# A change to a kernel

A Trainium2 kernel in raw Bass. Each change is traced through the code before it is run; then its result is given, and at the end why.

## The inputs

From the reference program:

~~~python
kernel_name = 'mk_flamingo_gated_d1_seqx_r4_7e94e8'
~~~

The reference program's inputs, by name, type and shape:

~~~text
x: float32 [4, 512, 512]
ctx_1024: float32 [4, 512, 256]
g_xattn: float32 [1]
g_ffn: float32 [1]
L0_xattn_Wq: float32 [128, 256]
L0_xattn_bq: float32 [128]
L0_xattn_Wk: float32 [128, 256]
L0_xattn_bk: float32 [128]
L0_ffn_gate_w: float32 [1408, 512]
L0_ffn_up_w: float32 [1408, 512]
L0_ffn_down_w: float32 [512, 1408]
L0_ffn_gate_s: float32 [1408]
L0_ffn_up_s: float32 [1408]
L0_ffn_down_s: float32 [512]
~~~

## The kernel

This version passes the check below.

~~~python
import concourse.bass as bass
from concourse import mybir
from concourse.alu_op_type import AluOpType as ALU
from contextlib import ExitStack
P = 128
B, S, C, D, F = 4, 512, 256, 128, 1408
T = S // P
CT = C // P
NU = F // P
GU = 2 * T * P
UW = GU + S
ROWS = 512.0
HIDDEN = 1.0 / 8.0
TINY = 1e-30
EPS = 1e-5
HI, LO = 0, 1
Q, K = 0, 1
GATE, UP = 0, 1
WARM_UP = 8
DMA = 16
RAW = 2
CTX = 3
AHEAD = 3
EVENTS = [("unit", 1), ("unit", 2), ("unit", 3), ("unit", 4), ("unit", 5), ("turn", (0, 1)),
          ("unit", 6), ("turn", (2,)), ("unit", 7), ("turn", (3,)), ("unit", 8), ("unit", 9), ("unit", 10),
          ("unit", NU)]
LAST_EVENTS = [e for e in EVENTS if e[0] == "unit" and e[1] < NU]
NE = len(EVENTS)
NTURN = sum(e[0] == "turn" for e in EVENTS)
HALVES = (slice(0, S // 2), slice(S // 2, S))
NOUT = B - 1 + T + 1
STATS_AFTER, NORM_AFTER, SHIFT_AFTER = 2, 4, 7
FLAG_BATCH, FLAG_TURN = 1, (2,)
def flamingo_kernel(nc, x, xT, ctxT, wqk, consts, wu, down_s, out):
    f32, f32r, f16, i32 = mybir.dt.float32, mybir.dt.float32r, mybir.dt.float16, mybir.dt.int32
    ACT = mybir.ActivationFunctionType
    AX = mybir.AxisListType
    ds = bass.ds
    with ExitStack() as stack:
        def sb(name, shape, dt=f32):
            return stack.enter_context(nc.sbuf_tensor(name, shape, dt))
        def sem(name):
            return stack.enter_context(nc.semaphore(name))
        X = sb("X", [P, B * T, S])
        W16 = sb("W16", [P, NU, UW], f16)
        wraw = sb("wraw", [P, RAW, UW])
        xs = sb("xs", [P, 2, T, S], f32r)
        rows16 = sb("rows16", [P, 2, 2, T, S], f16)
        hid16 = sb("hid16", [P, 2, T, S], f16)
        qk_mem = sb("qk_mem", [P, 2 * 2 * 2 * S], f32r)
        csp1 = sb("csp1", [P, 2, CT, S], f32r)
        wqs = sb("wqs", [P, 2, 2, CT, P], f32r)
        mixT = sb("mixT", [P, 2, T, S], f32r)
        work = sb("work", [P, T, S])
        xraw = sb("xraw", [P, T, S])
        xn = sb("xn", [P, T, S])
        craw = sb("craw", [P, CTX, CT, S])
        dsb = sb("dsb", [P, S])
        ident = sb("ident", [P, P])
        ones = sb("ones", [P, P])
        prod = sb("prod", [P, 2, NU])
        prod_sum = sb("prod_sum", [P, 1])
        bound = sb("bound", [P, 4])
        half = sb("half", [P, T])
        small = sb("small", [P, 2 + 2 + 2 * NU])
        tg = sb("tg", [P, 2])
        usc = sb("usc", [P, 2, NU])
        st = sb("st", [P, T, 6])
        mv = sb("mv", [P, T, 2])
        ve = sb("ve", [P, T])
        rs = sb("rs", [P, T])
        st2 = sb("st2", [P, T, 6])
        mv2 = sb("mv2", [P, T, 2])
        ve2 = sb("ve2", [P, T])
        rs2 = sb("rs2", [P, T])
        nb2 = sb("nb2", [P, T])
        s1 = sb("s1", [P, B * T])
        nb = sb("nb", [P, B * T])
        nmax = sb("nmax", [P, T])
        rsum = sb("rsum", [P, T])
        rinv = sb("rinv", [P, T])
        odd = sb("odd", [P, NU])
        oddp = sb("oddp", [P, 1])
        flag = sb("flag", [1, 1], i32)
        csp = [mixT[:, :, 0:CT, :], csp1]
        qks = [qk_mem[:, q * 2048:(q + 1) * 2048].rearrange("p (a m s) -> p a m s", a=2, m=2) for q in range(2)]
        wqraw = work[:, 0, :]
        hid = work[:, 2:4, :]
        silu_out = craw[:, 0:2, 0, :]
        bias, g2 = small[:, 0:2], small[:, 2:4]
        scales = small[:, 4:].rearrange("p (m u) -> p m u", m=2)
        scaled = xraw
        g_hi, g_lo = qk_mem[:, 0:UW], qk_mem[:, UW:2 * UW]
        def fl(ap):
            return ap.bitcast(f32)
        sc = stack.enter_context(nc.psum_tensor("sc", [P, T, S], f32))
        slot = stack.enter_context(nc.psum_tensor("slot", [P, T, S], f32))
        wqk_in, small_in, xt_in, dsb_in = (sem(n) for n in ("wqk_in", "small_in", "xt_in", "dsb_in"))
        ctx_in = [sem(f"ctx_in{b}") for b in range(B)]
        ctx0_half_in, ctx0_half_hi, ctx0_half_lo = (sem(n) for n in ("ctx0_half_in", "ctx0_half_hi", "ctx0_half_lo"))
        x_in = [sem(f"x_in{b}") for b in range(B)]
        w_in = [sem(f"w_in{q}") for q in range(RAW)]
        const_set, ident_set, ident_ready, tanh_ready = (sem(n) for n in (
            "const_set", "ident_set", "ident_ready", "tanh_ready"))
        wqk_hi, wqk_lo, ctx_hi = sem("wqk_hi"), sem("wqk_lo"), sem("ctx_hi")
        ctx_lo = [sem(f"ctx_lo{b}") for b in range(B)]
        proj_done, qk_hi, qk_lo = sem("proj_done"), sem("qk_hi"), sem("qk_lo")
        score_done, max_ready, exp_done, inv_ready, attn_ready = (sem(n) for n in (
            "score_done", "max_ready", "exp_done", "inv_ready", "attn_ready"))
        turned, turned_hi, turned_lo = sem("turned"), sem("turned_hi"), sem("turned_lo")
        xt_hi, xt_lo = sem("xt_hi"), sem("xt_lo")
        stats_raw, stats_ready, var_ready, rstd_ready, s1_ready, scale_ready = (sem(n) for n in (
            "stats_raw", "stats_ready", "var_ready", "rstd_ready", "s1_ready", "scale_ready"))
        mix_done, shifted, x1_added = sem("mix_done"), sem("shifted"), sem("x1_added")
        w_hi, w_checked, odd_summed, odd_total, flag_ready, dsb_ready, usc_ready = (sem(n) for n in (
            "w_hi", "w_checked", "odd_summed", "odd_total", "flag_ready", "dsb_ready", "usc_ready"))
        prods, prods_summed, bound_total, bound_kept, bound_inv, bound_ready = (sem(n) for n in (
            "prods", "prods_summed", "bound_total", "bound_kept", "bound_inv", "bound_ready"))
        stats2_raw, stats2_ready, var2_ready, rstd2_ready, shift2_ready, normed = (sem(n) for n in (
            "stats2_raw", "stats2_ready", "var2_ready", "rstd2_ready", "shift2_ready", "normed"))
        turned2, first_hi, first_lo = sem("turned2"), sem("first_hi"), sem("first_lo")
        slot_ready, slot_free, silu_done, hid_hi, hid_lo, next_hi = (sem(n) for n in (
            "slot_ready", "slot_free", "silu_done", "hid_hi", "hid_lo", "next_hi"))
        bank_done, part_done, part_scaled, part_ready, half_scaled, out_free, y_ready, y_last, y_out = (sem(n) for n in (
            "bank_done", "part_done", "part_scaled", "part_ready", "half_scaled", "out_free", "y_ready", "y_last", "y_out"))
        g_raw, g_whi, g_wlo, g_stats, g_agg, g_var, g_rstd, g_norm, g_turned, g_thi, g_tlo = (sem(n) for n in (
            "g_raw", "g_whi", "g_wlo", "g_stats", "g_agg", "g_var", "g_rstd", "g_norm", "g_turned", "g_thi", "g_tlo"))
        g_gu, g_silu, g_hid, g_hhi, g_hlo, g_down, g_scaled, g_added, g_out = (sem(n) for n in (
            "g_gu", "g_silu", "g_hid", "g_hhi", "g_hlo", "g_down", "g_scaled", "g_added", "g_out"))
        block = stack.enter_context(nc.Block())
        def by_weights(eng, general, fast):
            eng.wait_ge(flag_ready, 1)
            some = eng.value_load(flag[0:1, 0:1], min_val=0, max_val=1)
            with eng.If(some > 0):
                general()
            with eng.Else():
                fast()
        def events(b):
            for j, (kind, what) in enumerate(LAST_EVENTS if b == B - 1 else EVENTS):
                yield kind, what, b * NE + 1 + j, (1 + j) % 2
        def proj_out(b, m):
            return sc[:, m, :] if b == B - 1 else slot[:, (2, 0, 2)[b] + m, :]
        def gate_up_weight(i, m, k):
            return W16[:, i, (m * T + k) * P:(m * T + k + 1) * P]
        def down_weight(i):
            return W16[:, i, GU:UW]
        @block.sync
        def _(sp):
            def load_weights(u):
                if u >= RAW:
                    sp.wait_ge(w_checked, u - RAW + 1)
                sp.dma_start(wraw[:, u % RAW, :], wu[u]).then_inc(w_in[u % RAW], DMA)
            def load_xt(b):
                if b > 0:
                    sp.wait_ge(xt_lo, b * T)
                sp.dma_start(xraw[:, :, :].rearrange("p k l -> p (k l)"), xT[b]).then_inc(xt_in, DMA)
            def load_x(b):
                sp.dma_start(X[:, b * T:(b + 1) * T, :].rearrange("p t n -> p (t n)"), x[b]).then_inc(x_in[b], DMA)
            def load_context(b):
                if b == CTX:
                    sp.wait_ge(ctx_lo[0], 1)
                sp.dma_start(craw[:, b % CTX, :, :].rearrange("p c s -> p (c s)"), ctxT[b]).then_inc(ctx_in[b], DMA)
            sp.dma_start(wqraw, wqk).then_inc(wqk_in, DMA)
            sp.dma_start(small[:, :], consts).then_inc(small_in, DMA)
            load_context(1)
            load_context(2)
            load_xt(0)
            load_x(0)
            load_context(3)
            load_x(1)
            sp.dma_start(dsb[:, :], down_s.partition_broadcast(P)).then_inc(dsb_in, DMA)
            load_xt(1)
            load_weights(0)
            load_weights(1)
            load_x(2)
            load_x(3)
            load_xt(2)
            load_xt(3)
            for u in range(2, NU):
                load_weights(u)
            for b in range(B - 1):
                sp.wait_ge(y_ready, (b + 1) * T)
                sp.dma_start(out[b], scaled[:, :, :].rearrange("p t n -> p (t n)")).then_inc(y_out, DMA)
            def last_out():
                b = B - 1
                for t in (0, 1):
                    sp.wait_ge(y_ready, b * T + t + 1)
                    sp.dma_start(out[b][:, t * S:(t + 1) * S], scaled[:, t, :]).then_inc(y_out, DMA)
                sp.wait_ge(y_last, 1)
                sp.dma_start(out[b][:, 2 * S:3 * S], scaled[:, 2, :]).then_inc(y_out, DMA)
                for n, half in enumerate(HALVES):
                    sp.wait_ge(y_last, n + 2)
                    sp.dma_start(out[b][:, (T - 1) * S + half.start:(T - 1) * S + half.stop],
                                 scaled[:, T - 1, half]).then_inc(y_out, DMA)
            def general():
                last_out()
                sp.wait_ge(y_out, NOUT * DMA)
                with sp.Fori(0, B) as b:
                    for i in range(NU):
                        if i == 0:
                            sp.wait_ge(g_norm, b + 1)
                        else:
                            sp.wait_ge(g_wlo, b * NU + i)
                        sp.dma_start(wraw[:, 0, :], wu[i]).then_inc(g_raw, DMA)
                    sp.wait_ge(g_added, b + 1)
                    sp.dma_start(out[ds(b, 1)].rearrange("o p f -> (o p) f"),
                                 scaled[:, :, :].rearrange("p t n -> p (t n)")).then_inc(g_out, DMA)
                sp.wait_ge(g_out, B * DMA)
            def fast():
                last_out()
                sp.wait_ge(y_out, NOUT * DMA)
            by_weights(sp, general, fast)
        @block.tensor
        def _(pe):
            MM = nc.tensor.matmul
            def project(b, maps=(Q, K)):
                w, ctx = wqs, csp[b % 2]
                if b == 0:
                    pe.wait_ge(ctx0_half_hi, 1)
                else:
                    pe.wait_ge(ctx_hi, b + 1)
                if b == 2:
                    pe.wait_ge(qk_lo, 2)
                if b == B - 1:
                    pe.wait_ge(exp_done, T + 2)
                for m in maps:
                    steps = [(HI, HI, 0), (LO, HI, 0), (HI, HI, 1), (LO, HI, 1), (HI, LO, 0), (HI, LO, 1)]
                    for n, (wp, cp, c) in enumerate(steps):
                        if b == 0 and m == Q and (wp, n) == (LO, 1):
                            pe.wait_ge(wqk_lo, 1)
                        if b == 0 and m == Q and n == 2:
                            pe.wait_ge(ctx_hi, 1)
                        if b == 0 and m == Q and n == 4:
                            pe.wait_ge(ctx0_half_lo, 1)
                        if m == Q and n == (5 if b == 0 else 4):
                            pe.wait_ge(ctx_lo[b], 1)
                        last = MM(proj_out(b, m), w[:, wp, m, c, :], ctx[:, cp, c, :],
                                  start=(n == 0), stop=(n == len(steps) - 1))
                    last.then_inc(proj_done, 1)
            def scores(b):
                qk = qks[b % 2]
                pe.wait_ge(qk_hi, 2 * b + 2)
                pe.wait_ge(qk_lo, 2 * b + 2)
                if b == 2:
                    pe.wait_ge(qk_lo, 2 * B)
                for t in range(T):
                    if b > 0:
                        pe.wait_ge(exp_done, (b - 1) * T + t + 1)
                    if b == 2 and t == 2:
                        pe.wait_ge(bound_kept, 1)
                    q = slice(t * P, (t + 1) * P)
                    MM(sc[:, t, :], qk[:, HI, Q, q], qk[:, HI, K, :], start=True, stop=False)
                    MM(sc[:, t, :], qk[:, LO, Q, q], qk[:, HI, K, :], start=False, stop=False)
                    MM(sc[:, t, :], qk[:, HI, Q, q], qk[:, LO, K, :], start=False, stop=True).then_inc(score_done, 1)
            def turn(bank, src, k):
                for t in range(T):
                    last = nc.tensor.transpose(bank[:, t * P:(t + 1) * P], src[:, t, k * P:(k + 1) * P], ident[:, :])
                return last
            def turn_attention(b, h):
                pe.wait_ge(attn_ready, (b + 1) * T)
                if b == 0:
                    pe.wait_ge(qk_lo, 4 + 2 * h)
                else:
                    pe.wait_ge(x1_added, (b - 1) * T + 2 * h + 2)
                turn(slot[:, 2 * h, :], work, 2 * h)
                turn(slot[:, 2 * h + 1, :], work, 2 * h + 1).then_inc(turned, 1)
            def mix(b, tiles):
                for h in range(2):
                    steps = [(k, xp, HI) for k in (2 * h, 2 * h + 1) for xp in (HI, LO)] + [(k, HI, LO) for k in (2 * h, 2 * h + 1)]
                    for t in tiles:
                        if t == 0:
                            pe.wait_ge((turned_lo, turned_hi)[h], 2 * b + 1 + h)
                        if h == 0:
                            pe.wait_ge(xt_lo, b * T + t + 1)
                        for n, (k, xp, ap) in enumerate(steps):
                            if t == 0 and h == 1 and n == 4:
                                pe.wait_ge(turned_lo, 2 * b + 2)
                            last = MM(slot[:, t, :], xs[:, xp, k, t * P:(t + 1) * P], mixT[:, ap, k, :],
                                      start=(h == 0 and n == 0), stop=(h == 1 and n == len(steps) - 1))
                        if h == 1:
                            last.then_inc(mix_done, 1)
            def gate_up(b, i, s):
                pe.wait_ge(w_hi, i % NU + 1)
                buf = (b + 1 + i // NU) % 2
                for m in (GATE, UP):
                    for k in range(T):
                        for ap in (HI, LO):
                            last = MM(sc[:, 2 * s + m, :], gate_up_weight(i % NU, m, k), rows16[:, buf, ap, k, :],
                                      start=(k == 0 and ap == HI), stop=(k == T - 1 and ap == LO))
                last.then_inc(slot_ready, 1)
            def down_step(i, t, hp, stop):
                return MM(slot[:, t, :], hid16[:, hp, i % T, t * P:(t + 1) * P], down_weight(i),
                          start=(i == 0 and hp == HI), stop=(i == stop and hp == LO))
            def down(b, i):
                pe.wait_ge(hid_lo, b * NU + i + 1)
                for t in range(T):
                    if i == 0 and b == 0:
                        pe.wait_ge(x1_added, (B - 1) * T + t + 1)
                    if i == 0 and b > 0:
                        pe.wait_ge(out_free, (b - 1) * T + t + 1)
                    final = NU - 4 if (b, t) == (B - 1, T - 1) else NU - 1
                    for hp in (HI, LO):
                        last = down_step(i, t, hp, final)
                    if i == final:
                        last.then_inc(bank_done if i == NU - 1 else part_done, 1)
            def downs_after(b, i):
                if b < B - 1 or i < NU - 3:
                    return [i - 1]
                return {NU - 3: [], NU - 2: [], NU - 1: [NU - 4]}[i]
            def last_downs(b):
                a, y, z = NU - 3, NU - 2, NU - 1
                order = [(0, a), (0, y), (1, a), (0, z), (1, y), (1, z), (2, a), (2, y), (2, z)]
                waited = 0
                for t, i in order:
                    if i > waited:
                        pe.wait_ge(hid_lo, b * NU + i + 1)
                        waited = i
                    for hp in (HI, LO):
                        last = down_step(i, t, hp, z)
                    if i == z:
                        last.then_inc(bank_done, 1)
                for n, half in enumerate(HALVES):
                    for i in (a, y, z):
                        for hp in (HI, LO):
                            last = MM(sc[:, 2 + n, half], hid16[:, hp, i % T, (T - 1) * P:T * P], down_weight(i)[:, half],
                                      start=(i == a and hp == HI), stop=(i == z and hp == LO))
                    last.then_inc(bank_done, 1)
            pe.wait_ge(ident_ready, 2)
            for n in range(WARM_UP):
                MM(sc[:, 0, 0:P], ident[:, :], ident[:, :], start=True, stop=True)
            pe.wait_ge(wqk_hi, 1)
            project(0)
            project(1, (Q,))
            scores(0)
            project(1, (K,))
            project(2)
            for b in range(B):
                turn_attention(b, 0)
                if b < B - 1:
                    scores(b + 1)
                else:
                    pe.wait_ge(first_hi, 2)
                    pe.wait_ge(first_lo, 2)
                    gate_up(0, 0, 0)
                turn_attention(b, 1)
                mix(b, (0, 1))
                if b == 0:
                    project(3)
                mix(b, (2,))
                if b == 0:
                    pe.wait_ge(prods_summed, 1)
                    pe.wait_ge(exp_done, T + 3)
                    MM(sc[:, 2, 0:1], ones[:, :], prod_sum[:, 0:1], start=True, stop=True).then_inc(bound_total, 1)
                if b == 2:
                    pe.wait_ge(exp_done, B * T)
                    pe.wait_ge(normed, T)
                    for k in range(T):
                        last = turn(sc[:, k, :], xn, k)
                        if k % 2:
                            last.then_inc(turned2, 1)
                mix(b, (3,))
            for b in range(B):
                for kind, what, e, s in events(b):
                    if e >= 2:
                        pe.wait_ge(slot_free, e - 1)
                    if kind == "unit":
                        if what == NU:
                            pe.wait_ge(next_hi, (b + 1) * NTURN)
                        gate_up(b, what, s)
                        for i in downs_after(b, what):
                            down(b, i)
                    else:
                        for n, k in enumerate(what):
                            if k == 0:
                                pe.wait_ge(normed, (b + 2) * T)
                            last = turn(sc[:, 2 * s + n, :], xn, k)
                        last.then_inc(slot_ready, 1)
                        if b == FLAG_BATCH and what == FLAG_TURN:
                            pe.wait_ge(odd_summed, 1)
                            MM(sc[0:1, 2 * s + 1, 0:1], oddp[:, 0:1], ones[:, 0:1], start=True, stop=True).then_inc(odd_total, 1)
            last_downs(B - 1)
            def general():
                with pe.Fori(0, B) as b:
                    pe.wait_ge(g_norm, b + 1)
                    for k in range(T):
                        last = turn(sc[:, k, :], xn, k)
                    last.then_inc(g_turned, 1)
                    pe.wait_ge(g_tlo, b + 1)
                    for i in range(NU):
                        pe.wait_ge(g_wlo, b * NU + i + 1)
                        for m in (GATE, UP):
                            for k in range(T):
                                w = slice((m * T + k) * P, (m * T + k + 1) * P)
                                MM(sc[:, m, :], g_hi[:, w], xs[:, HI, k, :], start=(k == 0), stop=False)
                                MM(sc[:, m, :], g_hi[:, w], xs[:, LO, k, :], start=False, stop=False)
                                last = MM(sc[:, m, :], g_lo[:, w], xs[:, HI, k, :], start=False, stop=(k == T - 1))
                        last.then_inc(g_gu, 1)
                        pe.wait_ge(g_hlo, b * NU + i + 1)
                        for t in range(T):
                            h = slice(t * P, (t + 1) * P)
                            MM(slot[:, t, :], mixT[:, HI, 0, h], g_hi[:, GU:UW], start=(i == 0), stop=False)
                            MM(slot[:, t, :], mixT[:, LO, 0, h], g_hi[:, GU:UW], start=False, stop=False)
                            last = MM(slot[:, t, :], mixT[:, HI, 0, h], g_lo[:, GU:UW], start=False, stop=(i == NU - 1))
                        last.then_inc(g_down, 1)
            def fast():
                pe.nop()
            by_weights(pe, general, fast)
        @block.scalar
        def _(act):
            A = nc.scalar.activation
            def context_hi(b):
                act.wait_ge(ctx_in[b], DMA)
                if b > 1:
                    act.wait_ge(proj_done, 2 * (b - 1))
                A(csp[b % 2][:, HI, :, :], craw[:, b % CTX, :, :], ACT.Copy).then_inc(ctx_hi, 1)
            def project_hi(b, m):
                act.wait_ge(proj_done, 2 * b + m + 1)
                if b > 1:
                    act.wait_ge(score_done, (b - 1) * T)
                A(qks[b % 2][:, HI, m, :], proj_out(b, m), ACT.Identity, bias=bias[:, m:m + 1]).then_inc(qk_hi, 1)
            def exp(b, t):
                act.wait_ge(max_ready, b * T + t + 1)
                A(work[:, t, :], sc[:, t, :], ACT.Exp, bias=nmax[:, t:t + 1],
                  accum_out=rsum[:, t:t + 1]).then_inc(exp_done, 1)
            def divide(b, t):
                act.wait_ge(inv_ready, b * T + t + 1)
                A(work[:, t, :], work[:, t, :], ACT.Copy, scale=rinv[:, t:t + 1]).then_inc(attn_ready, 1)
            def turned_hi_half(b, h):
                k = 2 * h
                act.wait_ge(turned, 2 * b + h + 1)
                A(mixT[:, HI, k:k + 2, :], slot[:, k:k + 2, :], ACT.Copy).then_inc(turned_hi, 1)
            def x_hi(b, t):
                if t == 0:
                    act.wait_ge(xt_in, (b + 1) * DMA)
                if b > 0:
                    act.wait_ge(mix_done, (b - 1) * T + t + 1)
                cols = slice(t * P, (t + 1) * P)
                A(xs[:, HI, :, cols], xraw[:, :, cols], ACT.Copy).then_inc(xt_hi, 1)
            def weights_hi(u):
                act.wait_ge(w_in[u % RAW], (u // RAW + 1) * DMA)
                A(W16[:, u, :], wraw[:, u % RAW, :], ACT.Sign).then_inc(w_hi, 1)
            def norm(b):
                act.wait_ge(shift2_ready, b + 1)
                if b == 1:
                    act.wait_ge(turned2, 2)
                for t in range(T):
                    A(xn[:, t, :], X[:, b * T + t, :], ACT.Identity, bias=nb2[:, t:t + 1], scale=rs2[:, t:t + 1]).then_inc(normed, 1)
            def shift(b, t):
                act.wait_ge(scale_ready, b + 1)
                act.wait_ge(normed, b * T + t + 1)
                row = X[:, b * T + t, :]
                A(row, row, ACT.Identity, bias=nb[:, b * T + t:b * T + t + 1]).then_inc(shifted, 1)
            for c in range(CT):
                act.dma_start(craw[:, 0, c, :], ctxT[0][:, c * S:(c + 1) * S]).then_inc((ctx0_half_in, ctx_in[0])[c], DMA)
            act.wait_ge(wqk_in, DMA)
            A(wqs[:, HI, :, :, :].rearrange("p m c d -> p (m c d)"), wqraw, ACT.Copy).then_inc(wqk_hi, 1)
            act.wait_ge(ctx_in[0], DMA)
            A(csp[0][:, HI, 1, :], craw[:, 0, 1, :], ACT.Copy).then_inc(ctx_hi, 1)
            context_hi(1)
            act.wait_ge(small_in, DMA)
            project_hi(0, Q)
            project_hi(0, K)
            A(tg[:, :], g2, ACT.Tanh).then_inc(tanh_ready, 1)
            context_hi(2)
            project_hi(1, Q)
            for t in range(T):
                exp(0, t)
            project_hi(1, K)
            divide(0, 3)
            project_hi(2, Q)
            x_hi(0, 0)
            project_hi(2, K)
            x_hi(0, 1)
            for b in range(B - 1):
                turned_hi_half(b, 0)
                if b == 0:
                    x_hi(0, 2)
                    x_hi(0, 3)
                    context_hi(3)
                turned_hi_half(b, 1)
                for t in range(T):
                    exp(b + 1, t)
                if b == 2:
                    norm(0)
                if b > 0:
                    x_hi(b + 1, 0)
                for t in range(T):
                    divide(b + 1, t)
                if b == 0:
                    project_hi(3, Q)
                    project_hi(3, K)
                    x_hi(1, 0)
                x_hi(b + 1, 1)
                if b == 2:
                    weights_hi(0)
                x_hi(b + 1, 2)
                if b == 2:
                    for h in range(2):
                        act.wait_ge(turned2, h + 1)
                        A(rows16[:, 1, HI, 2 * h:2 * h + 2, :], sc[:, 2 * h:2 * h + 2, :], ACT.Copy, scale=ROWS).then_inc(first_hi, 1)
                x_hi(b + 1, 3)
            b = B - 1
            turned_hi_half(b, 0)
            weights_hi(1)
            turned_hi_half(b, 1)
            def silu(e, u, s):
                act.wait_ge(slot_ready, e + 1)
                A(silu_out[:, s, :], sc[:, 2 * s + GATE, :], ACT.Silu, scale=usc[:, GATE, u % NU:u % NU + 1]).then_inc(silu_done, 1)
            def hidden_hi(e, u, n):
                act.wait_ge(slot_free, e + 1)
                A(hid16[:, HI, (u % NU) % T, :], hid[:, n % 2, :], ACT.Copy).then_inc(hid_hi, 1)
            act.wait_ge(usc_ready, 2)
            silu(0, 0, 0)
            norm(1)
            weights_hi(2)
            act.wait_ge(mix_done, B * T)
            hidden_hi(0, 0, 0)
            weights_hi(3)
            for b in range(B):
                for kind, what, e, s in events(b):
                    if kind == "unit":
                        silu(e, what, s)
                        hidden_hi(e, what, b * NU + what)
                        if b == 0 and what + AHEAD < NU:
                            weights_hi(what + AHEAD)
                        if what == NORM_AFTER and 0 < b < B - 1:
                            norm(b + 1)
                        if SHIFT_AFTER <= what < SHIFT_AFTER + T:
                            shift(b, what - SHIFT_AFTER)
                    else:
                        act.wait_ge(slot_ready, e + 1)
                        k, n = what[0], len(what)
                        A(rows16[:, b % 2, HI, k:k + n, :], sc[:, 2 * s:2 * s + n, :], ACT.Copy, scale=ROWS).then_inc(next_hi, 1)
            def general():
                with act.Fori(0, B) as b:
                    act.wait_ge(g_turned, b + 1)
                    A(xs[:, HI, :, :], sc[:, :, :], ACT.Copy, scale=ROWS).then_inc(g_thi, 1)
                    for i in range(NU):
                        act.wait_ge(g_raw, b * (NU * DMA) + (i + 1) * DMA)
                        if i > 0:
                            act.wait_ge(g_down, b * NU + i)
                        A(g_hi, wraw[:, 0, :], ACT.Copy).then_inc(g_whi, 1)
                        act.wait_ge(g_gu, b * NU + i + 1)
                        A(silu_out[:, 0, :], sc[:, GATE, :], ACT.Silu, scale=usc[:, GATE, i:i + 1]).then_inc(g_silu, 1)
                        act.wait_ge(g_hid, b * NU + i + 1)
                        A(mixT[:, HI, 0, :], hid[:, 0, :], ACT.Copy).then_inc(g_hhi, 1)
            def fast():
                act.nop()
            by_weights(act, general, fast)
        @block.vector
        def _(dve):
            V = nc.vector
            def context_lo(b):
                dve.wait_ge(ctx_hi, b + 1)
                V.tensor_tensor(csp[b][:, LO, :, :], craw[:, b, :, :], fl(csp[b][:, HI, :, :]),
                                ALU.subtract).then_inc(ctx_lo[b], 1)
            def project_lo(b, m):
                dve.wait_ge(qk_hi, 2 * b + m + 1)
                V.scalar_tensor_tensor(out=qks[b % 2][:, LO, m, :], in0=proj_out(b, m), scalar=bias[:, m:m + 1],
                                       in1=fl(qks[b % 2][:, HI, m, :]), op0=ALU.add, op1=ALU.subtract).then_inc(qk_lo, 1)
            def row_max(b, t):
                dve.wait_ge(score_done, b * T + t + 1)
                V.tensor_reduce(nmax[:, t:t + 1], sc[:, t, :], AX.X, ALU.max, negate=True).then_inc(max_ready, 1)
            def inverse_sums(b, t, n):
                dve.wait_ge(exp_done, b * T + t + n)
                V.reciprocal(rinv[:, t:t + n], rsum[:, t:t + n]).then_inc(inv_ready, n)
            def divide(b, t):
                dve.wait_ge(inv_ready, b * T + t + 1)
                V.tensor_scalar(work[:, t, :], work[:, t, :], rinv[:, t:t + 1], None, ALU.mult).then_inc(attn_ready, 1)
            def row_stats(b, tiles):
                dve.wait_ge(x_in[b], DMA)
                for t in tiles:
                    V.bn_stats(st[:, t, :], X[:, b * T + t, :]).then_inc(stats_raw, 1)
            def mean_scale(b):
                dve.wait_ge(stats_raw, (b + 1) * T)
                for t in range(T):
                    V.bn_aggr(mv[:, t, :], st[:, t, :]).then_inc(stats_ready, 1)
                dve.wait_ge(stats_ready, (b + 1) * T)
                V.tensor_scalar(ve[:, :], mv[:, :, 1], EPS, None, ALU.add).then_inc(var_ready, 1)
            def mix_scale(b):
                dve.wait_ge(tanh_ready, 1)
                dve.wait_ge(rstd_ready, b + 1)
                r = slice(b * T, (b + 1) * T)
                V.tensor_scalar(s1[:, r], rs[:, :], tg[:, 0:1], None, ALU.mult).then_inc(s1_ready, 1)
                dve.wait_ge(s1_ready, b + 1)
                V.scalar_tensor_tensor(out=nb[:, r], in0=mv[:, :, 0], scalar=-1.0, in1=s1[:, r],
                                       op0=ALU.mult, op1=ALU.mult).then_inc(scale_ready, 1)
            def turned_lo_half(b, h):
                k = 2 * h
                dve.wait_ge(turned_hi, 2 * b + h + 1)
                V.tensor_tensor(mixT[:, LO, k:k + 2, :], slot[:, k:k + 2, :], fl(mixT[:, HI, k:k + 2, :]),
                                ALU.subtract).then_inc(turned_lo, 1)
            def x1(b, t):
                dve.wait_ge(mix_done, b * T + t + 1)
                row = X[:, b * T + t, :]
                V.scalar_tensor_tensor(out=row, in0=slot[:, t, :], scalar=s1[:, b * T + t:b * T + t + 1],
                                       in1=row, op0=ALU.mult, op1=ALU.add).then_inc(x1_added, 1)
            def row_stats2(b):
                dve.wait_ge(x1_added, (b + 1) * T)
                for t in range(T):
                    V.bn_stats(st2[:, t, :], X[:, b * T + t, :]).then_inc(stats2_raw, 1)
            def variance2(b):
                dve.wait_ge(stats2_raw, (b + 1) * T)
                for t in range(T):
                    V.bn_aggr(mv2[:, t, :], st2[:, t, :]).then_inc(stats2_ready, 1)
                dve.wait_ge(stats2_ready, (b + 1) * T)
                V.tensor_scalar(ve2[:, :], mv2[:, :, 1], EPS, None, ALU.add).then_inc(var2_ready, 1)
            def shift2(b):
                dve.wait_ge(rstd2_ready, b + 1)
                V.scalar_tensor_tensor(out=nb2[:, :], in0=mv2[:, :, 0], scalar=-1.0, in1=rs2[:, :],
                                       op0=ALU.mult, op1=ALU.mult).then_inc(shift2_ready, 1)
            def weights_check(u):
                dve.wait_ge(w_hi, u + 1)
                raw = wraw[:, u % RAW, :]
                V.scalar_tensor_tensor(out=raw, in0=raw, scalar=1.0, in1=W16[:, u, :],
                                       op0=ALU.mult, op1=ALU.not_equal, accum_out=odd[:, u:u + 1]).then_inc(w_checked, 1)
            dve.wait_ge(ctx0_half_in, DMA)
            V.tensor_copy(csp[0][:, HI, 0, :], craw[:, 0, 0, :]).then_inc(ctx0_half_hi, 1)
            dve.wait_ge(wqk_hi, 1)
            V.tensor_tensor(wqs[:, LO, :, :, :].rearrange("p m c d -> p (m c d)"), wqraw,
                            fl(wqs[:, HI, :, :, :].rearrange("p m c d -> p (m c d)")), ALU.subtract).then_inc(wqk_lo, 1)
            for c in range(CT):
                dve.wait_ge((ctx0_half_hi, ctx_hi)[c], 1)
                V.tensor_tensor(csp[0][:, LO, c, :], craw[:, 0, c, :], fl(csp[0][:, HI, c, :]),
                                ALU.subtract).then_inc((ctx0_half_lo, ctx_lo[0])[c], 1)
            context_lo(1)
            dve.wait_ge(small_in, DMA)
            project_lo(0, Q)
            project_lo(0, K)
            project_lo(1, Q)
            for t in range(T):
                row_max(0, t)
            inverse_sums(0, 0, 2)
            divide(0, 0)
            inverse_sums(0, 2, 2)
            divide(0, 1)
            project_lo(1, K)
            divide(0, 2)
            project_lo(2, Q)
            project_lo(2, K)
            for b in range(B - 1):
                turned_lo_half(b, 0)
                if b == 2:
                    shift2(0)
                for t in range(T):
                    row_max(b + 1, t)
                turned_lo_half(b, 1)
                if b == 0:
                    row_stats(0, range(T))
                    mean_scale(0)
                inverse_sums(b + 1, 0, 2)
                row_stats(b + 1, (0,))
                inverse_sums(b + 1, 2, 2)
                if b == 0:
                    mix_scale(0)
                    V.tensor_tensor(prod[:, 0, :], scales[:, GATE, :], scales[:, UP, :], ALU.mult).then_inc(prods, 1)
                    dve.wait_ge(prods, 1)
                    V.scalar_tensor_tensor(out=prod[:, 1, :], in0=prod[:, 0, :], scalar=1.0, in1=prod[:, 0, :],
                                           op0=ALU.mult, op1=ALU.mult, accum_out=prod_sum[:, 0:1]).then_inc(prods_summed, 1)
                x1(b, 0)
                row_stats(b + 1, (1, 2))
                x1(b, 1)
                if b == 0:
                    project_lo(3, Q)
                    project_lo(3, K)
                row_stats(b + 1, (3,))
                mean_scale(b + 1)
                if b == 1:
                    row_stats2(0)
                x1(b, 2)
                if b == 0:
                    dve.wait_ge(bound_total, 1)
                    V.tensor_scalar(bound[:, 0:1], sc[:, 2, 0:1], TINY, None, ALU.max).then_inc(bound_kept, 1)
                if b < 2:
                    mix_scale(b + 1)
                if b == 1:
                    variance2(0)
                if b == 2:
                    for h in range(2):
                        dve.wait_ge(first_hi, h + 1)
                        V.scalar_tensor_tensor(out=rows16[:, 1, LO, 2 * h:2 * h + 2, :], in0=sc[:, 2 * h:2 * h + 2, :], scalar=ROWS,
                                               in1=rows16[:, 1, HI, 2 * h:2 * h + 2, :],
                                               op0=ALU.mult, op1=ALU.subtract).then_inc(first_lo, 1)
                    mix_scale(b + 1)
                x1(b, 3)
            turned_lo_half(B - 1, 0)
            dve.wait_ge(bound_inv, 1)
            V.tensor_scalar(usc[:, GATE, :], scales[:, GATE, :], 1.0 / ROWS, None, ALU.mult).then_inc(usc_ready, 1)
            V.tensor_scalar(usc[:, UP, :], scales[:, UP, :], bound[:, 1:2], HIDDEN / ROWS, ALU.mult, ALU.mult).then_inc(usc_ready, 1)
            V.reciprocal(bound[:, 2:3], bound[:, 1:2]).then_inc(bound_ready, 1)
            dve.wait_ge(bound_ready, 1)
            V.tensor_scalar(bound[:, 3:4], bound[:, 2:3], tg[:, 1:2], 1.0 / HIDDEN, ALU.mult, ALU.mult).then_inc(bound_ready, 1)
            row_stats2(1)
            variance2(1)
            turned_lo_half(B - 1, 1)
            shift2(1)
            weights_check(0)
            dve.wait_ge(dsb_in, DMA)
            dve.wait_ge(bound_ready, 2)
            V.tensor_scalar(dsb[:, :], dsb[:, :], bound[:, 3:4], None, ALU.mult).then_inc(dsb_ready, 1)
            def hidden(e, u, s, n):
                dve.wait_ge(silu_done, n + 1)
                V.scalar_tensor_tensor(out=hid[:, n % 2, :], in0=sc[:, 2 * s + UP, :], scalar=usc[:, UP, u % NU:u % NU + 1],
                                       in1=silu_out[:, s, :], op0=ALU.mult, op1=ALU.mult).then_inc(slot_free, 1)
            def hidden_lo(u, n):
                dve.wait_ge(hid_hi, n + 1)
                V.tensor_tensor(hid16[:, LO, (u % NU) % T, :], hid[:, n % 2, :], hid16[:, HI, (u % NU) % T, :],
                                ALU.subtract).then_inc(hid_lo, 1)
            dve.wait_ge(usc_ready, 2)
            hidden(0, 0, 0, 0)
            x1(B - 1, 0)
            weights_check(1)
            x1(B - 1, 1)
            weights_check(2)
            x1(B - 1, 2)
            hidden_lo(0, 0)
            x1(B - 1, 3)
            weights_check(3)
            for b in range(B):
                last = b == B - 1
                turns = 0
                for kind, what, e, s in events(b):
                    n = b * NU + what if kind == "unit" else 0
                    if kind == "unit":
                        if n >= 2:
                            dve.wait_ge(hid_lo, n - 1)
                        hidden(e, what, s, n)
                        hidden_lo(what, n)
                        if b == 0 and what + AHEAD < NU:
                            weights_check(what + AHEAD)
                        if b == 0 and what == NU - 1:
                            dve.wait_ge(w_checked, NU)
                            V.reduce_sum(oddp[:, :], odd[:, :], AX.X).then_inc(odd_summed, 1)
                        if what == STATS_AFTER and 0 < b < B - 1:
                            row_stats2(b + 1)
                        if what == STATS_AFTER + 1 and 0 < b < B - 1:
                            variance2(b + 1)
                        if what == NORM_AFTER and 0 < b < B - 1:
                            shift2(b + 1)
                    else:
                        turns += 1
                        if b == FLAG_BATCH and what == FLAG_TURN:
                            dve.wait_ge(odd_total, 1)
                            V.tensor_scalar(flag[:, :], sc[0:1, 2 * s + 1, 0:1], 0.0, None, ALU.is_gt).then_inc(flag_ready, 1)
                        dve.wait_ge(next_hi, b * NTURN + turns)
                        k, n = what[0], len(what)
                        V.scalar_tensor_tensor(out=rows16[:, b % 2, LO, k:k + n, :], in0=sc[:, 2 * s:2 * s + n, :], scalar=ROWS,
                                               in1=rows16[:, b % 2, HI, k:k + n, :],
                                               op0=ALU.mult, op1=ALU.subtract).then_inc(slot_free, 1)
                if b == 0:
                    dve.wait_ge(dsb_ready, 1)
                else:
                    dve.wait_ge(y_out, b * DMA)
                if not last:
                    for t in range(T):
                        dve.wait_ge(bank_done, b * T + t + 1)
                        V.tensor_tensor(scaled[:, t, :], slot[:, t, :], dsb[:, :], ALU.mult).then_inc(out_free, 1)
                else:
                    dve.wait_ge(part_done, 1)
                    V.tensor_tensor(scaled[:, 3, :], slot[:, 3, :], dsb[:, :], ALU.mult).then_inc(part_scaled, 1)
                    for t in range(T - 1):
                        dve.wait_ge(bank_done, b * T + t + 1)
                        V.tensor_tensor(scaled[:, t, :], slot[:, t, :], dsb[:, :], ALU.mult).then_inc(out_free, 1)
                    dve.wait_ge(out_free, b * T + 3)
                    dve.wait_ge(shifted, b * T + 3)
                    V.tensor_tensor(scaled[:, 2, :], X[:, b * T + 2, :], scaled[:, 2, :], ALU.add).then_inc(y_last, 1)
                    dve.wait_ge(part_ready, 1)
                    for n, half in enumerate(HALVES):
                        dve.wait_ge(bank_done, b * T + 4 + n)
                        V.tensor_tensor(work[:, 0, half], sc[:, 2 + n, half], dsb[:, half], ALU.mult).then_inc(half_scaled, 1)
                        dve.wait_ge(half_scaled, n + 1)
                        V.tensor_tensor(scaled[:, 3, half], work[:, 0, half], scaled[:, 3, half], ALU.add).then_inc(y_last, 1)
            def general():
                dve.wait_ge(y_out, NOUT * DMA)
                with dve.Fori(0, B) as b:
                    for t in range(T):
                        V.bn_stats(st2[:, t, :], Xrow(b, t)).then_inc(g_stats, 1)
                    dve.wait_ge(g_stats, b * T + T)
                    V.memset(ve2[:, :], 0.0)
                    for t in range(T):
                        V.bn_aggr(mv2[:, t, :], st2[:, t, :]).then_inc(g_agg, 1)
                    dve.wait_ge(g_agg, b * T + T)
                    V.tensor_scalar(ve2[:, :], mv2[:, :, 1], EPS, None, ALU.add).then_inc(g_var, 1)
                    dve.wait_ge(g_rstd, b + 1)
                    for t in range(T):
                        last = V.tensor_scalar(xn[:, t, :], Xrow(b, t), mv2[:, t, 0:1], rs2[:, t:t + 1], ALU.subtract, ALU.mult)
                    last.then_inc(g_norm, 1)
                    dve.wait_ge(g_thi, b + 1)
                    V.scalar_tensor_tensor(out=xs[:, LO, :, :], in0=sc[:, :, :], scalar=ROWS, in1=fl(xs[:, HI, :, :]),
                                           op0=ALU.mult, op1=ALU.subtract).then_inc(g_tlo, 1)
                    for i in range(NU):
                        dve.wait_ge(g_silu, b * NU + i + 1)
                        V.scalar_tensor_tensor(out=hid[:, 0, :], in0=sc[:, UP, :], scalar=usc[:, UP, i:i + 1],
                                               in1=silu_out[:, 0, :], op0=ALU.mult, op1=ALU.mult).then_inc(g_hid, 1)
                        dve.wait_ge(g_hhi, b * NU + i + 1)
                        V.tensor_tensor(mixT[:, LO, 0, :], hid[:, 0, :], fl(mixT[:, HI, 0, :]), ALU.subtract).then_inc(g_hlo, 1)
                    dve.wait_ge(g_down, b * NU + NU)
                    for t in range(T):
                        V.tensor_tensor(scaled[:, t, :], slot[:, t, :], dsb[:, :], ALU.mult).then_inc(g_scaled, 1)
                    dve.wait_ge(g_scaled, b * T + T)
                    for t in range(T):
                        last = V.tensor_tensor(scaled[:, t, :], Xrow(b, t), scaled[:, t, :], ALU.add)
                    last.then_inc(g_added, 1)
                    dve.wait_ge(g_out, b * DMA + DMA)
            def Xrow(b, t):
                return X[:, :, :].rearrange("p t n -> p (t n)")[:, ds(b * (T * S) + t * S, S)]
            def fast():
                dve.nop()
            by_weights(dve, general, fast)
        @block.gpsimd
        def _(pool):
            G = nc.gpsimd
            G.memset(half[:, :], -0.5).then_inc(const_set, 1)
            G.memset(ones[:, :], 1.0).then_inc(ident_ready, 1)
            G.memset(ident[:, :], 1.0).then_inc(ident_set, 1)
            pool.wait_ge(ident_set, 1)
            G.affine_select(out=ident[:, :], in_=ident[:, :], compare_op=ALU.is_equal, fill=0.0, base=0,
                            pattern=[[-1, P]], channel_multiplier=1).then_inc(ident_ready, 1)
            pool.wait_ge(const_set, 1)
            def x_lo(b, t):
                pool.wait_ge(xt_hi, b * T + t + 1)
                cols = slice(t * P, (t + 1) * P)
                G.tensor_tensor(xs[:, LO, :, cols], xraw[:, :, cols], fl(xs[:, HI, :, cols]),
                                ALU.subtract).then_inc(xt_lo, 1)
            def context_lo(b):
                pool.wait_ge(ctx_hi, b + 1)
                G.tensor_tensor(csp[b % 2][:, LO, :, :], craw[:, b % CTX, :, :], fl(csp[b % 2][:, HI, :, :]),
                                ALU.subtract).then_inc(ctx_lo[b], 1)
            def rstd(b):
                pool.wait_ge(var_ready, b + 1)
                G.tensor_tensor(rs[:, :], ve[:, :], half[:, :], ALU.pow).then_inc(rstd_ready, 1)
            def rstd2(b):
                pool.wait_ge(var2_ready, b + 1)
                G.tensor_tensor(rs2[:, :], ve2[:, :], half[:, :], ALU.pow).then_inc(rstd2_ready, 1)
            context_lo(2)
            x_lo(0, 0)
            x_lo(0, 1)
            context_lo(3)
            x_lo(0, 2)
            x_lo(0, 3)
            rstd(0)
            for b in range(B - 1):
                x_lo(b + 1, 0)
                rstd(b + 1)
                x_lo(b + 1, 1)
                x_lo(b + 1, 2)
                if b == 0:
                    pool.wait_ge(bound_kept, 1)
                    G.tensor_tensor(bound[:, 1:2], bound[:, 0:1], half[:, 0:1], ALU.pow).then_inc(bound_inv, 1)
                if b == 1:
                    rstd2(0)
                x_lo(b + 1, 3)
            rstd2(1)
            for b in range(B):
                if 0 < b < B - 1:
                    rstd2(b + 1)
                if b == B - 1:
                    pool.wait_ge(part_scaled, 1)
                    pool.wait_ge(shifted, B * T)
                    G.tensor_tensor(scaled[:, 3, :], X[:, B * T - 1, :], scaled[:, 3, :], ALU.add).then_inc(part_ready, 1)
                for t in range(T) if b < B - 1 else (0, 1):
                    pool.wait_ge(out_free, b * T + t + 1)
                    pool.wait_ge(shifted, b * T + t + 1)
                    G.tensor_tensor(scaled[:, t, :], X[:, b * T + t, :], scaled[:, t, :], ALU.add).then_inc(y_ready, 1)
            def general():
                with pool.Fori(0, B) as b:
                    pool.wait_ge(g_var, b + 1)
                    G.tensor_tensor(rs2[:, :], ve2[:, :], half[:, :], ALU.pow).then_inc(g_rstd, 1)
                    for i in range(NU):
                        pool.wait_ge(g_whi, b * NU + i + 1)
                        G.tensor_tensor(g_lo, wraw[:, 0, :], fl(g_hi), ALU.subtract).then_inc(g_wlo, 1)
            def fast():
                pool.nop()
            by_weights(pool, general, fast)
def kernel(**inputs):
    import numpy as np
    import concourse.bacc as bacc
    from concourse.bass_utils import run_bass_kernel_spmd
    a = {k: np.asarray(v) for k, v in inputs.items()}
    def rows(w, tiles):
        return w.reshape(w.shape[0], tiles, P, -1).transpose(0, 2, 1, 3).reshape(w.shape[0], P, -1)
    def by_unit(w):
        return w.T.reshape(T, P, NU, P).transpose(2, 1, 0, 3).reshape(NU, P, T * P)
    wq, wk = a["L0_xattn_Wq"].T, a["L0_xattn_Wk"].T
    arrays = {
        "x": rows(a["x"], T),
        "xT": rows(a["x"].transpose(0, 2, 1), T),
        "ctxT": rows(a["ctx_1024"].transpose(0, 2, 1), CT),
        "wqk": np.concatenate([rows(wq[None], CT)[0], rows(wk[None], CT)[0]], axis=1),
        "consts": np.concatenate([np.stack([a["L0_xattn_bq"], a["L0_xattn_bk"]], axis=1),
                                  np.broadcast_to(np.concatenate([a["g_xattn"], a["g_ffn"]]), (P, 2)),
                                  a["L0_ffn_gate_s"].reshape(NU, P).T, a["L0_ffn_up_s"].reshape(NU, P).T], axis=1),
        "wu": np.concatenate([by_unit(a["L0_ffn_gate_w"]), by_unit(a["L0_ffn_up_w"]),
                              a["L0_ffn_down_w"].T.reshape(NU, P, S)], axis=2),
        "down_s": a["L0_ffn_down_s"],
    }
    arrays = {k: np.ascontiguousarray(v) for k, v in arrays.items()}
    nc = bacc.Bacc("TRN2", target_bir_lowering=False, num_devices=1)
    args = [nc.dram_tensor(k, v.shape, mybir.dt.from_np(v.dtype), kind="ExternalInput").ap() for k, v in arrays.items()]
    out = nc.dram_tensor("out", (B, P, T * S), mybir.dt.float32, kind="ExternalOutput").ap()
    flamingo_kernel(nc, *args, out)
    y = run_bass_kernel_spmd(nc, [arrays], core_ids=[0]).results[0]["out"]
    return y.reshape(B, P, T, S).transpose(0, 2, 1, 3).reshape(B, S, S)
~~~

## The check

Each version is built for the chip and then run in the instruction-level simulator with its race detector on. The run must end, and the outputs must be finite and agree with the reference within bounds. A version can fail by a data race, a semaphore race, a deadlock, NaN or inf, wrong values, a read of memory that it has not written, or a refusal by the build. The simulator fills memory that was never written with NaN and refuses most reads of bytes that still belong to an earlier tile.

## Change 1, to the kernel above

~~~diff
--- before.py
+++ after.py
@@ -46,8 +46,10 @@
         wraw = sb("wraw", [P, RAW, UW])
         xs = sb("xs", [P, 2, T, S], f32r)
         rows16 = sb("rows16", [P, 2, 2, T, S], f16)
-        hid16 = sb("hid16", [P, 2, T, S], f16)
-        qk_mem = sb("qk_mem", [P, 2 * 2 * 2 * S], f32r)
+        pad = nc.sbuf_base
+        hid16 = None
+        qk_mem = nc.alloc_sbuf_tensor_at("qk_mem", [P, 2 * 2 * 2 * S], f32r, offset=150000//64*64)
+        hid16 = nc.alloc_sbuf_tensor_at("hid16", [P, 2, T, S], f16, offset=150000//64*64)
         csp1 = sb("csp1", [P, 2, CT, S], f32r)
         wqs = sb("wqs", [P, 2, 2, CT, P], f32r)
         mixT = sb("mixT", [P, 2, T, S], f32r)
~~~

### Trace

1. The diff has one hunk, with four effects.
 - `pad = nc.sbuf_base` is added, and no printed line uses it.
 - `hid16 = None` is a placeholder, rebound two lines later.
 - `qk_mem` (f32r, [P, 4096]) leaves the `sb` stack for a fixed offset, `150000//64*64`.
 - `hid16` (f16, [P, 2, 4, 512]) gets the same fixed offset.
 No semaphore, PSUM bank or index changes.

2. Offsets. 150000//64 = 2343, and 2343*64 = 149952. `qk_mem` takes 4096*4 = 16384 bytes, so it covers 149952..166336. `hid16` takes 2*4*512*2 = 8192 bytes, so it covers 149952..158144. The two now share bytes.

3. Is the sharing between these two harmful? The last attention reads of `qk_mem` are the matmuls of `scores(3)`, issued at b=2. The first write of `hid16` is `hidden_hi(0, 0, 0)`, after `act.wait_ge(mix_done, B * T)`, which is 16. The sixteenth `mix_done` comes from a matmul issued after `scores(3)`, and the Trainium skill's TensorE page states that matmuls start and complete in program order. The low-half writes by Vector are covered by `pe.wait_ge(qk_lo, 2 * B)` in `scores(2)`. This pair is ordered in the main phase.

4. The pair in `general()`: `A(g_hi, ...)` writes `qk_mem` after `g_turned`, which the PE increments after `last_downs(B - 1)`, the last reader of `hid16`. Vector's last `hidden_lo` precedes that through `hid_lo`. This also closes, so the mutual alias looks deliberate and survives.

5. What else lies at 149952? The stack is summed from its base:
 - X 32768; W16 11*1536*2 = 33792, giving 66560.
 - wraw 12288, giving 78848; xs 16384, giving 95232; rows16 16384, giving 111616.
 - `hid16` and `qk_mem` no longer add their 24576 bytes.
 - csp1 8192, giving 119808; wqs 4096, giving 123904; mixT 16384, giving 140288.
 - work 8192, giving 148480; xraw 8192, covering 148480..156672.
 - xn 8192, covering 156672..164864; craw 12288, covering 164864..177152.
 With a base near zero and a stack that goes on from `rows16`, `qk_mem` covers most of `xraw`, all of `xn` and the first 1472 bytes of `craw`. A modest nonzero base only shifts which part of `work`, `xraw` or `xn` is hit.

6. Could the stack step around the fixed block? No printed line reserves it, and `pad` is unused. If the fixed allocation instead raised the stack to 158144 or 166336, the buffers from csp1 to craw (65536 bytes), then dsb, ident and ones (3072), would end at 226752 or 234944 before the small ones. About 208 KiB, 212992 bytes, is usable by the Trainium skill's SBUF page, so that reading ends in a build refusal. Whether the builder checks a fixed address for overlap is not printed.

7. Following the overlap: are the accesses to `xraw` ordered with those to `qk_mem`? SP issues `load_xt(0)` with no wait, and it writes all of `xraw`, increasing `xt_in`. Scalar runs `project_hi(0, Q)` after `wait_ge(small_in, DMA)` and `wait_ge(proj_done, 1)`. It writes `qks[0][:, HI, 0, :]`, bytes 149952..152000, inside `xraw`. Scalar's first `xt_in` wait is in `x_hi(0, 0)`, many instructions later. The PE's first projection waits on weights and context of batch 0 only. `small_in` comes from an earlier DMA, and the DMA page states that DMAs on one queue are not ordered in completion. Nothing orders the transfer with this write.

8. Does the fault reach further? `project_lo(0, Q)` writes 154048..156096, also inside `xraw`. `scores(0)` reads these bytes with no `xt_in` wait, so the xT transfer and Q/K can destroy each other. `qks[1]` starts at 158144 and lies over `xn` and the start of `craw`; its LO K part, 164288..166336, reaches slot 0 of `craw`. `load_context(3)` writes that slot after `ctx_lo[0]` alone, while `project_lo(1, K)` writes the same bytes, a second unordered pair. Wrong values would follow too.

9. Weighing. The alias of `hid16` with `qk_mem` closes. The fixed block over the live stack does not: the first fault met is the `load_xt(0)` DMA against Scalar's or Vector's first writes of `qk_mem`, unordered on every schedule. Wrong values rank after it, since the race detector sees the conflict first. A refusal by the build is the remaining alternative, if the allocator tracks the fixed range. The forecast is a data race.

Verdict before the run: it fails with a data race (chance of passing: 4 in 100).

### Result

The version failed with a data race.

~~~text
RaceCondition: Single-core race (core 0)
WRITE(qk_mem_49) without proper synchronization with prior op READ(mixT) which is PE instruction #19, but this WRITE is only synchronized with PE instructions through #14.
Prior Instruction I-221 :  PE Matmult out=[dt.float32@slot_set+1536:[[2048, 128], [1, 512]]] in=[dt.float32r@mixT_set+2048:[[4096, 128], [1, 512]], dt.float32r@wqs_set+256:[[1024, 128], [1, 128]]] start_tensor_calc=False stop_tensor_calc=False tile_size=(128, 128) tile_position=(0, 0) 
Current Instruction I-2430 : ACT Activation wait:S[proj_done]>=1 out=[dt.float32r@qk_mem_49_set:[[4096, 128], [1, 512]]] in=[dt.float32@slot_set+1024:[[2048, 128], [1, 512]], dt.float32@small_set:[[26, 128], [1, 1]], 1, 0] func=ActivationFunctionType.Identity  update:S[qk_hi]++1
~~~

## Trying a fix

Step 5 found the fault: a fixed block over the live stack. The overlap with mixT implies a base near 16384, placing mixT LO at 148480..150528 for PE #19's read; ACT's qk_mem write at 149952, after proj_done 1, trails only PE #14.

~~~diff
--- before.py
+++ after.py
@@ -49,6 +49,6 @@
         pad = nc.sbuf_base
         hid16 = None
-        qk_mem = nc.alloc_sbuf_tensor_at("qk_mem", [P, 2 * 2 * 2 * S], f32r, offset=150000//64*64)
-        hid16 = nc.alloc_sbuf_tensor_at("hid16", [P, 2, T, S], f16, offset=150000//64*64)
+        qk_mem = nc.alloc_sbuf_tensor_at("qk_mem", [P, 2 * 2 * 2 * S], f32r, offset=205000//64*64)
+        hid16 = nc.alloc_sbuf_tensor_at("hid16", [P, 2, T, S], f16, offset=205000//64*64)
         csp1 = sb("csp1", [P, 2, CT, S], f32r)
         wqs = sb("wqs", [P, 2, 2, CT, P], f32r)
~~~

Both tensors move to 204992 and keep their alias. With base 16384, the stack through ones ends at 196608, and the small buffers add 888 bytes before padding, so the block lies above them. It ends at 221376, below the original stack's end of at least 222072. The alias is ordered by mix_done 16. The remaining risks are an allocator rule not shown and an imprecise base estimate. Chance of passing: 88 in 100.

The patched version passed the check.

The run confirms that the block at 204992 clears every live buffer and that the alias of `hid16` with `qk_mem` is ordered in the phases the check ran; no chip ran it. The fault is cured, with no wait added; only the offset 149952 is given up. The base near 16384 remains inferred. "mixT LO at 148480..150528" is only its first tile: LO runs to 156672.

## Why change 1 failed

SBUF buffers that share bytes need waits or explicit drains that order an engine's writes of the shared bytes through either against the uses of those bytes through the other, whatever the waits or drains were written for. Here no wait orders Scalar's write of `qk_mem` after the matmul's read of `mixT`; the code and the message show this. Before the change, separate stack ranges protected these lines, so `proj_done` had only to guard the projection that Scalar reads. A chip would be harmed too: the engines are unsynchronized by the Trainium skill's overview, and a matmul could read Q values as context remainders (not run).

The trace in hindsight. Right kind, wrong pair: the fault reported is `qk_mem` over `mixT`, not `xraw`. Steps 2 and 5 decided it, with the fixed block over the live stack. The addresses below take the likely base of 16384.

Step 5 is false in "only shifts which part of `work`, `xraw` or `xn` is hit": that base brings `mixT` under the block.

Step 7's "inside `xraw`" is false for the Q write, and step 8's "also inside `xraw`" for 154048..156096: both lie in `mixT`. Step 8's "`qks[1]` starts at 158144 and lies over `xn` and the start of `craw`" is false too: it covers `work` from byte 1472 on and the first 1472 bytes of `xraw`. The LO K part does not reach "slot 0 of `craw`", which starts at 181248, so the pair of `load_context(3)` with `project_lo(1, K)` does not exist. The bytes of `scores(0)` are safe from the xT transfer, since `qks[0]` ends at 158144 and `xraw` starts at 164864.

Step 9 repeats the `load_xt(0)` pair with the first writes of `qk_mem`. It is false for the same reason: the transfer shares bytes only with the LO K part of `qks[1]`.

The failing run settles step 6: no refusal, no raised stack. Step 6 also measures end addresses against 212992 as if the stack began at zero. If the base of 16384 is the reserved scratch, the usable range ends at 229376. The smaller of its two raised stacks, 226752 plus 888 bytes of small buffers before padding, need not have been refused. In the patched version the fixed block lies above the stack, and only `hid16` and `qk_mem` share bytes.

To carry over. When a buffer moves from the stack to a fixed SBUF offset, add up the stack with its base, here likely 16 KiB, to name the buffers beneath, then check whether the existing waits order every write of the shared bytes against the reads and writes of the other buffer.
